# A change to a kernel

A Trainium2 kernel in Tile. Each change is traced through the code before it is run; then its result is given, and at the end why.

## The inputs

From the reference program:

~~~python
kernel_name = 'mk_decoder_preln_d1_seqx_r2_2d5325'
~~~

The reference program's inputs, by name, type and shape:

~~~text
x: float32 [4, 2048, 512]
ctx_1024: float32 [4, 128, 512]
mask_BxS2_bf1: bool [4, 128]
L0_attn_qkv_w: float32 [1536, 512]
L0_attn_qkv_b: float32 [1536]
L0_attn_out_w: float32 [512, 512]
L0_attn_out_b: float32 [512]
L0_xattn_Wq: float32 [512, 512]
L0_xattn_bq: float32 [512]
L0_xattn_Wk: float32 [512, 512]
L0_xattn_bk: float32 [512]
L0_xattn_Wv: float32 [512, 512]
L0_xattn_bv: float32 [512]
L0_xattn_Wo: float32 [512, 512]
L0_xattn_bo: float32 [512]
L0_ffn_Win: float32 [512, 64]
L0_ffn_bin_: float32 [64]
L0_ffn_W1: float32 [64, 16]
L0_ffn_b1: float32 [64, 16]
L0_ffn_W2: float32 [64, 16]
L0_ffn_b2: float32 [64]
L0_ffn_Wout: float32 [64, 512]
L0_ffn_bout: float32 [512]
~~~

## The kernel

This version passes the check below. Parts that the changes do not touch are left out, as marked.

~~~python
import math
from contextlib import ExitStack
import concourse.bass as bass
import concourse.tile as tile
from concourse import mybir
from concourse.masks import make_identity
from concourse._compat import with_exitstack
F32 = mybir.dt.float32
F32R = mybir.dt.float32r
AF = mybir.ActivationFunctionType
ALU = mybir.AluOpType
AX = mybir.AxisListType
PSUM = bass.MemoryType.PSUM
DRAM = bass.MemoryType.DRAM
P = 128
EPS = 1e-5
MASKED_BIAS = -10000.0
MASK_FILL = -1e8
@with_exitstack
def decoder_layer(
    ctx: ExitStack,
    tc: tile.TileContext,
# ... lines 23 to 29 left out
    wq_t: bass.AP,
    bq: bass.AP,
    wk_t: bass.AP,
    bk: bass.AP,
# ... lines 34 to 46 left out
):
    nc = tc.nc
    T, L, E = x.shape
    KV = ctx_t.shape[2]
    M, INNER = w1.shape
    H = 16
    D = E // H
    NC = E // P
    HC = P // D
    NB = L // P
    NT = 4
    N = NT * P
    NU = L // N
    NJ = INNER // 2
# ... lines 61 to 68 stand in the diff
    def all_partitions(src, n, name, pool, dtype=F32):
        t = pool.tile([P, n], dtype, name=name)
        nc.gpsimd.dma_start(out=t, in_=src.partition_broadcast(P))
        return t
    def per_feature(src, name, pool):
        t = pool.tile([P, NC], F32, name=name)
        with nc.allow_non_contiguous_dma(reason="a bias, once"):
            nc.gpsimd.dma_start(out=t, in_=src.rearrange("(c p) -> p c", p=P))
        return t
    def column(src):
        return src.rearrange("(m o) -> m o", o=1)
    def split3(ps, lh, ll, rh, rl, n):
        for c in range(n):
            nc.tensor.matmul(ps, lh(c), rh(c), start=(c == 0), stop=False)
            nc.tensor.matmul(ps, lh(c), rl(c), start=False, stop=False)
            nc.tensor.matmul(ps, ll(c), rh(c), start=False, stop=(c == n - 1))
    ident = const.tile([P, P], F32, name="ident")
    make_identity(nc, ident)
    neg_half = const.tile([P, NT], F32, name="neg_half")
    nc.gpsimd.memset(neg_half, -0.5)
    x1 = [dram.tile([T, P, E], F32, name=f"x1_{b}") for b in range(NB)]
    wq_d = [dram.tile([P, NC, E], F32, name=f"wq_d{i}") for i in range(2)]
    wo_d = [dram.tile([P, NC, E], F32, name=f"wo_d{i}") for i in range(2)]
    win_d = [dram.tile([P, NC, 2 * M], F32, name=f"win_d{i}") for i in range(2)]
    wout_d = [dram.tile([P, E], F32, name=f"wout_d{i}") for i in range(2)]
    kt_d = [dram.tile([E, T * KV], F32, name=f"kt_d{i}") for i in range(2)]
    kx_d = dram.tile([4, T * KV], F32, name="kx_d")
    v_d = dram.tile([KV, T, E], F32, name="v_d")
    bias_d = [dram.tile([P, E], F32, name=f"bias_d{i}") for i in range(2)]
    def layernorm(xt, pool):
        stats = pool.tile([P, NT, 6], F32, name="stats")
        mv = pool.tile([P, NT, 2], F32, name="mv")
# ... lines 101 to 107 stand in the diff
        nc.vector.scalar_tensor_tensor(shift, mv[:, :, 0], -1.0, rstd, ALU.mult, ALU.mult)
        return rstd, shift
# ... lines 110 to 120 stand in the diff
        nc.vector.tensor_tensor(dl, ps, dh, ALU.subtract)
# ... lines 122 to 132 stand in the diff
            if scale == 1.0:
                nc.scalar.copy(dh, st)
                nc.gpsimd.tensor_tensor(dl, st, dh, ALU.subtract)
            else:
                nc.scalar.mul(dh, st, scale)
                nc.vector.scalar_tensor_tensor(dl, st, scale, dh, ALU.mult, ALU.subtract)
# ... lines 139 to 148 stand in the diff
        wol = wts.tile([P, NC, E], F32R, name="wol")
        for i in range(3):
            for c in range(NC):
                cols = slice(i * E, (i + 1) * E)
                split_weight(
                    qkv_wt[c * P : (c + 1) * P, cols], wh[:, c, cols], wl[:, c, cols], SCALE if i == 0 else 1.0
                )
        bqk = all_partitions(qkv_b[0 : 2 * E], 2 * E, "bqk", wts)
        nc.vector.tensor_scalar(bqk[:, 0:E], bqk[:, 0:E], SCALE, None, ALU.mult)
        def folded(bias_v, bias_o, w, name, pool, keep=None):
            bcol = per_feature(bias_v, name + "c", two)
            bc = one.tile([P, NC, P], F32, name="bc")
            nc.vector.tensor_copy(bc, bcol.unsqueeze(2).to_broadcast([P, NC, P]))
            ps = ps_mm.tile([P, E], F32, name="mm")
            for c in range(NC):
                nc.tensor.matmul(ps, bc[:, c, :], w(c), start=(c == 0), stop=(c == NC - 1))
            b = pool.tile([P, E], F32, name=name)
            nc.gpsimd.dma_start(out=b, in_=bias_o.partition_broadcast(P))
            nc.vector.tensor_tensor(b, ps, b, ALU.add)
            return b
        def split_square(src, dst):
            raw = one.tile([P, NC, E], F32, name="raw")
            nc.sync.dma_start(out=raw, in_=src.rearrange("(c p) f -> p c f", p=P))
            for c in range(NC):
                dst(c, raw[:, c, :])
            return lambda c: raw[:, c, :]
        def to_out(c, st):
            nc.scalar.copy(woh[:, c, :], st)
# ... lines 177 to 229 stand in the diff
            nc.vector.tensor_tensor(sc, sc, mx.unsqueeze(2).to_broadcast([P, T, T, H]), ALU.subtract)
            nc.scalar.activation(sc, sc, AF.Exp)
# ... lines 232 to 281 stand in the diff
                    h = stage.tile([P, E], F32R, name="sth")
                    lo = stage.tile([P, E], F32R, name="stl")
                    split_weight(wq_t[c * P : (c + 1) * P, :], h, lo, SCALE)
                    move(nc.sync, out=wq_d[0][:, c, :], in_=h)
                    move(nc.sync, out=wq_d[1][:, c, :], in_=lo)
            elif step == 1:
                def to_dram(c, st):
                    h = stage.tile([P, E], F32R, name="sth")
                    lo = stage.tile([P, E], F32R, name="stl")
                    nc.scalar.copy(h, st)
                    nc.gpsimd.tensor_tensor(lo, st, h, ALU.subtract)
                    move(nc.sync, out=wo_d[0][:, c, :], in_=h)
                    move(nc.sync, out=wo_d[1][:, c, :], in_=lo)
                w = split_square(wo_t, to_dram)
                b = folded(bv, bo, w, "b2_cross", two)
                nc.sync.dma_start(out=bias_d[0], in_=b)
            elif step == 2:
                st = stage.tile([P, NC, 2 * M], F32, name="st512")
                for i in range(2):
                    nc.sync.dma_start(
                        out=st[:, :, i * M : (i + 1) * M], in_=win.rearrange("(c p) m -> p c m", p=P)
# ... lines 303 to 305 left out
                nc.scalar.copy(h, st)
                nc.gpsimd.tensor_tensor(lo, st, h, ALU.subtract)
                move(nc.sync, out=win_d[0], in_=h)
                move(nc.sync, out=win_d[1], in_=lo)
                st = stage.tile([P, E], F32, name="st512")
                for i in range(2):
                    nc.sync.dma_start(out=st[i * M : (i + 1) * M, :], in_=wout)
                h = stage.tile([P, E], F32R, name="sth")
                lo = stage.tile([P, E], F32R, name="stl")
                nc.scalar.copy(h, st)
                nc.gpsimd.tensor_tensor(lo, st, h, ALU.subtract)
                move(nc.sync, out=wout_d[0], in_=h)
                move(nc.sync, out=wout_d[1], in_=lo)
                bcol = two.tile([P, 1], F32, name="b2c")
                nc.gpsimd.dma_start(out=bcol[0:M], in_=column(b2))
                bc = one.tile([P, NC, P], F32, name="bc")
                nc.vector.tensor_copy(bc[0:M, 0, :], bcol[0:M].to_broadcast([M, P]))
                ps = ps_mm.tile([P, E], F32, name="mm")
                nc.tensor.matmul(ps, bc[0:M, 0, :], st[0:M, :], start=True, stop=True)
                b = two.tile([P, E], F32, name="b2_cross")
                nc.gpsimd.dma_start(out=b, in_=bout.partition_broadcast(P))
                nc.vector.tensor_tensor(b, ps, b, ALU.add)
                nc.sync.dma_start(out=bias_d[1], in_=b)
            elif step == 3:
                ct = one.tile([P, NC, T * KV], F32, name="raw")
                nc.sync.dma_start(out=ct, in_=ctx_t.rearrange("(c p) t k -> p c (t k)", p=P))
                mask8 = all_partitions(mask, T * KV, "mask8", one, mybir.dt.uint8)
                valid = one.tile([P, T * KV], F32, name="valid")
                nc.vector.tensor_copy(valid, mask8)
                bk_sb = per_feature(bk, "bk_sb", one)
                fill = stage.tile([P, T * KV], F32, name="st512")
                nc.vector.tensor_scalar(fill, valid, -1.0, -MASK_FILL, ALU.add, ALU.mult)
                h = stage.tile([P, T * KV], F32R, name="sth")
                lo = stage.tile([P, T * KV], F32R, name="stl")
                nc.vector.tensor_copy(h, fill)
                nc.vector.tensor_tensor(lo, fill, h, ALU.subtract)
                move(nc.sync, out=kx_d[0:1, :], in_=h[0:1, :])
                move(nc.sync, out=kx_d[1:2, :], in_=lo[0:1, :])
                ones = stage.tile([P, T * KV], F32R, name="sth")
                nc.vector.tensor_scalar(ones, valid, 0.0, 1.0, ALU.mult, ALU.add)
                move(nc.sync, out=kx_d[2:4, :], in_=ones[0:2, :])
                for f in range(NC):
                    wk = stage.tile([P, NC, P], F32, name="st512")
                    nc.sync.dma_start(
                        out=wk, in_=wk_t[:, f * P : (f + 1) * P].rearrange("(c p) f -> p c f", p=P)
                    )
                    ps = ps_mm.tile([P, T * KV], F32, name="mm")
                    for c in range(NC):
                        nc.tensor.matmul(ps, wk[:, c, :], ct[:, c, :], start=(c == 0), stop=(c == NC - 1))
                    kf = stage.tile([P, T * KV], F32, name="st512")
                    nc.vector.scalar_tensor_tensor(kf, ps, bk_sb[:, f : f + 1], valid, ALU.add, ALU.mult)
                    h = stage.tile([P, T * KV], F32R, name="sth")
                    lo = stage.tile([P, T * KV], F32R, name="stl")
                    nc.vector.tensor_copy(h, kf)
                    nc.gpsimd.tensor_tensor(lo, kf, h, ALU.subtract)
                    move(nc.sync, out=kt_d[0][f * P : (f + 1) * P, :], in_=h)
                    move(nc.sync, out=kt_d[1][f * P : (f + 1) * P, :], in_=lo)
                for f in range(NC):
                    wv = stage.tile([P, NC, P], F32, name="st512")
                    nc.sync.dma_start(
                        out=wv, in_=wv_t[:, f * P : (f + 1) * P].rearrange("(c p) f -> p c f", p=P)
                    )
                    ps = ps_mm.tile([P, T, P], F32, name="mm")
                    for t in range(T):
                        for c in range(NC):
                            nc.tensor.matmul(
                                ps[:, t, :],
                                ct[:, c, t * KV : (t + 1) * KV],
                                wv[:, c, :],
                                start=(c == 0),
                                stop=(c == NC - 1),
                            )
# ... lines 378 to 393 stand in the diff
    def fetched(src, shape, name, dtype=F32R):
# ... lines 395 to 407 stand in the diff
    w1_sb = wts.tile([P, NJ], F32, name="w1_sb")
    b1_sb = wts.tile([P, NJ], F32, name="b1_sb")
    w2_sb = wts.tile([P, NJ], F32, name="w2_sb")
    with nc.allow_non_contiguous_dma(reason="small weights, once"):
        for i in range(2):
            rows = slice(i * M, (i + 1) * M)
            js = slice(i * NJ, (i + 1) * NJ)
            nc.gpsimd.dma_start(out=bin2[rows, :], in_=column(bin_))
# ... lines 416 to 619 stand in the diff
    from concourse.bass_utils import run_bass_kernel_spmd
    def as_is(name):
# ... lines 622 to 627 stand in the diff
        "mask": as_is("mask_BxS2_bf1").view(np.uint8).reshape(-1),
        "qkv_wt": flipped("L0_attn_qkv_w"),
# ... lines 630 to 639 stand in the diff
        "bo": as_is("L0_xattn_bo"),
        "win": as_is("L0_ffn_Win"),
        "bin_": as_is("L0_ffn_bin_"),
        "w1": as_is("L0_ffn_W1"),
        "b1": as_is("L0_ffn_b1"),
        "w2": as_is("L0_ffn_W2"),
        "b2": as_is("L0_ffn_b2"),
        "wout": as_is("L0_ffn_Wout"),
        "bout": as_is("L0_ffn_bout"),
    }
    nc = bacc.Bacc("TRN2", target_bir_lowering=False, num_devices=1)
    arrays, args = {}, []
    for name, a in given.items():
        arrays[f"in_{name}"] = a
        args.append(
            nc.dram_tensor(f"in_{name}", a.shape, mybir.dt.from_np(a.dtype), kind="ExternalInput").ap()
# ... lines 656 to 662 stand in the diff
~~~

## The check

Each version is built for the chip and then run in the instruction-level simulator with its race detector on. The run must end, and the outputs must be finite and agree with the reference within bounds. A version can fail by a data race, a semaphore race, a deadlock, NaN or inf, wrong values, a read of memory that it has not written, or a refusal by the build. The simulator fills memory that was never written with NaN and refuses most reads of bytes that still belong to an earlier tile. Tile gives a tile its slot at its first write; tiles of one tag take their slots in the order in which the code first writes them, while other ready work may be reordered; a deadlock over slots is found when the kernel is built. The race detector takes semaphore waits and drains, with what follows from them, as order. Queue order serves between TensorE's matmuls and transposes, except in the row-tile case below; on another engine it does not order a compute instruction's write after an earlier compute instruction's read, whatever the distance. It also counts as data races, when nothing orders them, two engines on one PSUM bank and 32-partition quadrant, reads included; two matmuls from different row tiles of one tiling mode into one bank and quadrant; and two Pool instructions in which different Q7 cores both read or both write the same 16 partitions, the cores being counted from each operand's start partition. A wait on an engine's compute instruction covers its earlier compute instructions. Most reads of SBUF or PSUM bytes last written under another tensor's name are refused, padding included.

## Change 1, to the kernel above

~~~diff
--- before.py
+++ after.py
@@ -61,8 +61,6 @@
     SCALE = 1.0 / math.sqrt(D)
     const = ctx.enter_context(tc.tile_pool(name="const", bufs=1))
     dram = ctx.enter_context(tc.tile_pool(name="dram", bufs=1, space=DRAM))
-    ps_mm = ctx.enter_context(tc.tile_pool(name="ps_mm", bufs=3, space=PSUM))
-    ps_tr = ctx.enter_context(tc.tile_pool(name="ps_tr", bufs=1, space=PSUM))
     def move(eng, out, in_):
         out, in_ = (a.bitcast(F32) if a.dtype == F32R else a for a in (out, in_))
         eng.dma_start(out=out, in_=in_)
@@ -101,7 +99,7 @@
         rstd = pool.tile([P, NT], F32, name="rstd")
         shift = pool.tile([P, NT], F32, name="shift")
         for i in range(NT):
-            nc.vector.bn_stats(stats[:, i, :], xt[:, i, :])
+            nc.vector.bn_stats(stats[:, i, :], xt[i])
             nc.vector.bn_aggr(mv[:, i, :], stats[:, i, :])
         nc.vector.tensor_scalar(rstd, mv[:, :, 1], EPS, None, ALU.add)
         nc.gpsimd.tensor_tensor(rstd, rstd, neg_half, ALU.pow)
@@ -110,11 +108,11 @@
     def normalised(xt, i, rstd, shift, pool):
         xn = pool.tile([P, E], F32, name="xn")
         nc.scalar.activation(
-            xn, xt[:, i, :], AF.Identity, bias=shift[:, i : i + 1], scale=rstd[:, i : i + 1]
+            xn, xt, AF.Identity, bias=shift[:, i : i + 1], scale=rstd[:, i : i + 1]
         )
         return xn
-    def transposed(dh, dl, src):
-        ps = ps_tr.tile([P, NC, P], F32, name="tr")
+    def transposed(dh, dl, src, pool, name):
+        ps = pool.tile([P, NC, P], F32, name=name)
         for c in range(NC):
             nc.tensor.transpose(ps[:, c, :], src[:, c * P : (c + 1) * P], ident)
         nc.scalar.copy(dh, ps)
@@ -122,11 +120,14 @@
     with ExitStack() as actx:
         wts = actx.enter_context(tc.tile_pool(name="wts", bufs=1))
         stage = actx.enter_context(tc.tile_pool(name="stage", bufs=2))
-        xp = actx.enter_context(tc.tile_pool(name="xp", bufs=2))
+        xp = actx.enter_context(tc.tile_pool(name="xp", bufs=10))
         one = actx.enter_context(tc.tile_pool(name="one", bufs=1))
         two = actx.enter_context(tc.tile_pool(name="two", bufs=2))
         three = actx.enter_context(tc.tile_pool(name="three", bufs=3))
-        ps_a = actx.enter_context(tc.tile_pool(name="ps_a", bufs=4, space=PSUM))
+        ps_mm = actx.enter_context(tc.tile_pool(name="ps_mm", bufs=1, space=PSUM))
+        ps_tr = actx.enter_context(tc.tile_pool(name="ps_tr", bufs=1, space=PSUM))
+        ps_a = actx.enter_context(tc.tile_pool(name="ps_a", bufs=3, space=PSUM))
+        ps_o = actx.enter_context(tc.tile_pool(name="ps_o", bufs=2, space=PSUM))
         def split_weight(src, dh, dl, scale=1.0, use=None, rows=P, n=E):
             st = stage.tile([P, n], F32, name=f"st{n}")
             nc.sync.dma_start(out=st[:rows], in_=src)
@@ -139,10 +140,13 @@
             if use is not None:
                 use(st)
         def load(b):
-            xt = xp.tile([P, T, E], F32, name="xt")
-            nc.sync.dma_start(out=xt, in_=x[:, b * P : (b + 1) * P, :].rearrange("t p e -> p t e"))
-            return xt
-        first = load(0)
+            state[b] = dict(x=[])
+            for t in range(T):
+                xt = xp.tile([P, E], F32, name="xt")
+                nc.sync.dma_start(out=xt, in_=x[t, b * P : (b + 1) * P, :])
+                state[b]["x"].append(xt)
+        state = {}
+        load(0)
         wh = wts.tile([P, NC, 3 * E], F32R, name="wh")
         wl = wts.tile([P, NC, 3 * E], F32R, name="wl")
         woh = wts.tile([P, NC, E], F32R, name="woh")
@@ -177,53 +181,63 @@
             nc.gpsimd.tensor_tensor(wol[:, c, :], st, woh[:, c, :], ALU.subtract)
         w = split_square(out_wt, to_out)
         b1_self = folded(qkv_b[2 * E : 3 * E], out_b, w, "b1_self", wts)
-        def self_attention(b, xt):
-            rstd, shift = layernorm(xt, two)
-            k = two.tile([P, T, E], F32, name="k")
-            v = two.tile([P, 6, E], F32, name="v")
-            vs = [v[:, 0, :], v[:, 1, :], v[:, 3, :], v[:, 4, :]]
-            sc = two.tile([P, T, T, H], F32, name="sc")
-            for t in range(T - 1):
-                nc.gpsimd.memset(sc[:, t, t + 1 :, :], MASKED_BIAS)
-            for t in range(T):
-                xn = normalised(xt, t, rstd, shift, two)
-                nc.gpsimd.tensor_tensor(xt[:, t, :], xt[:, t, :], b1_self, ALU.add)
-                xh = three.tile([P, NC, P], F32R, name="xh")
-                xl = three.tile([P, NC, P], F32R, name="xl")
-                transposed(xh, xl, xn)
-                q = two.tile([P, E], F32, name="q")
-                for i, dst in enumerate((q, k[:, t, :], vs[t])):
-                    ps = ps_a.tile([P, E], F32, name="mma")
-                    cols = slice(i * E, (i + 1) * E)
-                    split3(
-                        ps,
-                        lambda c: xh[:, c, :],
-                        lambda c: xl[:, c, :],
-                        lambda c: wh[:, c, cols],
-                        lambda c: wl[:, c, cols],
-                        NC,
-                    )
-                    if i == 2:
-                        nc.scalar.copy(dst, ps)
-                    else:
-                        nc.vector.tensor_tensor(dst, ps, bqk[:, cols], ALU.add)
-                for s0 in range(0, t + 1, 2):
-                    n = min(2, t + 1 - s0)
-                    prod = two.tile([P, 2, E], F32, name="prod")
-                    nc.vector.tensor_tensor(
-                        prod[:, :n, :],
-                        k[:, s0 : s0 + n, :],
-                        q.unsqueeze(1).to_broadcast([P, n, E]),
-                        ALU.mult,
-                    )
-                    nc.vector.tensor_reduce(
-                        sc[:, t, s0 : s0 + n, :],
-                        prod[:, :n, :].rearrange("p s (h d) -> p s h d", d=D),
-                        AX.X,
-                        ALU.add,
-                    )
-            nc.gpsimd.tensor_tensor(v[:, 2, :], v[:, 3, :], v[:, 4, :], ALU.add)
-            nc.gpsimd.tensor_tensor(v[:, 5, :], v[:, 1, :], v[:, 2, :], ALU.add)
+        def statistics(b):
+            state[b]["ln"] = layernorm(state[b]["x"], two)
+        def front(b, t):
+            s = state[b]
+            rstd, shift = s["ln"]
+            xn = normalised(s["x"][t], t, rstd, shift, two)
+            nc.gpsimd.tensor_tensor(s["x"][t], s["x"][t], b1_self, ALU.add)
+            xh = three.tile([P, NC, P], F32R, name="xh")
+            xl = three.tile([P, NC, P], F32R, name="xl")
+            transposed(xh, xl, xn, ps_tr, "trx")
+            s[t] = (xh, xl)
+        def scores(b, t):
+            s = state[b]
+            if t == 0:
+                s["k"] = two.tile([P, T, E], F32, name="k")
+                s["v"] = two.tile([P, 6, E], F32, name="v")
+                s["sc"] = two.tile([P, T, T, H], F32, name="sc")
+                for i in range(T - 1):
+                    nc.gpsimd.memset(s["sc"][:, i, i + 1 :, :], MASKED_BIAS)
+            k, v, sc = s["k"], s["v"], s["sc"]
+            xh, xl = s[t]
+            q = two.tile([P, E], F32, name="q")
+            for i, dst in enumerate((q, k[:, t, :], v[:, (0, 1, 3, 4)[t], :])):
+                ps = ps_a.tile([P, E], F32, name="mma")
+                cols = slice(i * E, (i + 1) * E)
+                split3(
+                    ps,
+                    lambda c: xh[:, c, :],
+                    lambda c: xl[:, c, :],
+                    lambda c: wh[:, c, cols],
+                    lambda c: wl[:, c, cols],
+                    NC,
+                )
+                if i == 2:
+                    nc.scalar.copy(dst, ps)
+                else:
+                    nc.vector.tensor_tensor(dst, ps, bqk[:, cols], ALU.add)
+            for s0 in range(0, t + 1, 2):
+                n = min(2, t + 1 - s0)
+                prod = two.tile([P, 2, E], F32, name="prod")
+                nc.vector.tensor_tensor(
+                    prod[:, :n, :],
+                    k[:, s0 : s0 + n, :],
+                    q.unsqueeze(1).to_broadcast([P, n, E]),
+                    ALU.mult,
+                )
+                nc.vector.tensor_reduce(
+                    sc[:, t, s0 : s0 + n, :],
+                    prod[:, :n, :].rearrange("p s (h d) -> p s h d", d=D),
+                    AX.X,
+                    ALU.add,
+                )
+            if t == T - 1:
+                nc.gpsimd.tensor_tensor(v[:, 2, :], v[:, 3, :], v[:, 4, :], ALU.add)
+                nc.gpsimd.tensor_tensor(v[:, 5, :], v[:, 1, :], v[:, 2, :], ALU.add)
+        def softmax(b):
+            sc = state[b]["sc"]
             mx = two.tile([P, T, H], F32, name="mx")
             sm = two.tile([P, T, H], F32, name="sm")
             nc.vector.tensor_reduce(mx, sc.rearrange("p t s h -> p t h s"), AX.X, ALU.max)
@@ -232,50 +246,49 @@
             nc.vector.tensor_reduce(sm, sc.rearrange("p t s h -> p t h s"), AX.X, ALU.add)
             nc.vector.reciprocal(sm, sm)
             nc.vector.tensor_tensor(sc, sc, sm.unsqueeze(2).to_broadcast([P, T, T, H]), ALU.mult)
-            for t in range(T):
-                at = two.tile([P, E], F32, name="at")
-                def weighted(eng, dst, s, slot, n=1):
-                    eng.tensor_tensor(
-                        dst.rearrange("p s (h d) -> p (s h) d", d=D),
-                        v[:, slot : slot + n, :].rearrange("p s (h d) -> p (s h) d", d=D),
-                        sc[:, t, s : s + n]
-                        .rearrange("p s h -> p (s h)")
-                        .unsqueeze(2)
-                        .to_broadcast([P, n * H, D]),
-                        ALU.mult,
-                    )
-                if t < 2:
-                    pr = two.tile([P, 2, E], F32, name="prg")
-                    eng = nc.gpsimd
-                    weighted(eng, pr[:, 0:1, :], 0, 0)
-                    weighted(eng, pr[:, 1:2, :], 1, 5 if t == 0 else 1)
-                    eng.tensor_tensor(at, pr[:, 0, :], pr[:, 1, :], ALU.add)
-                    if t == 1:
-                        pr = two.tile([P, 2, E], F32, name="prg")
-                        weighted(eng, pr[:, 0:1, :], 2, 2)
-                        eng.tensor_tensor(at, at, pr[:, 0, :], ALU.add)
-                else:
-                    eng = nc.vector
-                    pr = two.tile([P, 2, E], F32, name="prod")
-                    pr2 = two.tile([P, 2, E], F32, name="prod")
-                    weighted(eng, pr, 0, 0, 2)
-                    weighted(eng, pr2, 2, 3, 2)
-                    eng.tensor_tensor(pr, pr, pr2, ALU.add)
-                    eng.tensor_tensor(at, pr[:, 0, :], pr[:, 1, :], ALU.add)
-                ah = two.tile([P, NC, P], F32R, name="ah")
-                al = two.tile([P, NC, P], F32R, name="al")
-                transposed(ah, al, at)
-                ps = ps_a.tile([P, E], F32, name="mma")
-                split3(
-                    ps,
-                    lambda c: ah[:, c, :],
-                    lambda c: al[:, c, :],
-                    lambda c: woh[:, c, :],
-                    lambda c: wol[:, c, :],
-                    NC,
+        def attend(b, t):
+            s = state[b]
+            v, sc, xt = s["v"], s["sc"], s["x"][t]
+            def weighted(eng, dst, i, slot, n=1):
+                eng.tensor_tensor(
+                    dst.rearrange("p s (h d) -> p (s h) d", d=D),
+                    v[:, slot : slot + n, :].rearrange("p s (h d) -> p (s h) d", d=D),
+                    sc[:, t, i : i + n]
+                    .rearrange("p s h -> p (s h)")
+                    .unsqueeze(2)
+                    .to_broadcast([P, n * H, D]),
+                    ALU.mult,
                 )
-                nc.vector.tensor_tensor(xt[:, t, :], ps, xt[:, t, :], ALU.add)
-            nc.scalar.dma_start(out=x1[b].rearrange("t p e -> p t e"), in_=xt)
+            at = two.tile([P, 1, E], F32, name="at")
+            if t < 2:
+                eng = nc.gpsimd
+                weighted(eng, at, 0, 0)
+                for i, slot in ((1, 5),) if t == 0 else ((1, 1), (2, 2)):
+                    pr = two.tile([P, 1, E], F32, name="prg")
+                    weighted(eng, pr, i, slot)
+                    eng.tensor_tensor(at, at, pr, ALU.add)
+            else:
+                eng = nc.vector
+                pr = two.tile([P, 2, E], F32, name="prod")
+                pr2 = two.tile([P, 2, E], F32, name="prod")
+                weighted(eng, pr, 0, 0, 2)
+                weighted(eng, pr2, 2, 3, 2)
+                eng.tensor_tensor(pr, pr, pr2, ALU.add)
+                eng.tensor_tensor(at[:, 0, :], pr[:, 0, :], pr[:, 1, :], ALU.add)
+            ah = two.tile([P, NC, P], F32R, name="ah")
+            al = two.tile([P, NC, P], F32R, name="al")
+            transposed(ah, al, at[:, 0, :], ps_tr, "tra")
+            ps = ps_o.tile([P, E], F32, name="mmo")
+            split3(
+                ps,
+                lambda c: ah[:, c, :],
+                lambda c: al[:, c, :],
+                lambda c: woh[:, c, :],
+                lambda c: wol[:, c, :],
+                NC,
+            )
+            nc.vector.tensor_tensor(xt, ps, xt, ALU.add)
+            nc.sync.dma_start(out=x1[b][t], in_=xt)
         def prepare_b(step):
             if step == 0:
                 for c in range(NC):
@@ -378,16 +391,35 @@
                     vf = stage.tile([P, T, P], F32, name="st512")
                     nc.scalar.copy(vf, ps)
                     nc.sync.dma_start(out=v_d[:, :, f * P : (f + 1) * P], in_=vf)
-        for b in range(NB):
-            xt = first if b == 0 else load(b)
-            self_attention(b, xt)
-            prepare_b(b - 1)
+        statistics(0)
+        front(0, 0)
+        for b in range(NB + 1):
+            if b + 1 < NB:
+                load(b + 1)
+            for t in range(T):
+                if b < NB:
+                    if t + 1 < T:
+                        front(b, t + 1)
+                    elif b + 1 < NB:
+                        front(b + 1, 0)
+                    scores(b, t)
+                    if t == 1 and b + 1 < NB:
+                        statistics(b + 1)
+                if b > 0:
+                    attend(b - 1, t)
+            if b < NB:
+                softmax(b)
+                prepare_b(b)
     wts = ctx.enter_context(tc.tile_pool(name="wts2", bufs=1))
-    xp = ctx.enter_context(tc.tile_pool(name="xp2", bufs=2))
     xtp = ctx.enter_context(tc.tile_pool(name="xtp", bufs=3))
     one = ctx.enter_context(tc.tile_pool(name="one2", bufs=1))
     two = ctx.enter_context(tc.tile_pool(name="two2", bufs=2))
-    three = ctx.enter_context(tc.tile_pool(name="three2", bufs=3))
+    six = ctx.enter_context(tc.tile_pool(name="six2", bufs=6))
+    four = ctx.enter_context(tc.tile_pool(name="four2", bufs=4))
+    ps_mm = ctx.enter_context(tc.tile_pool(name="ps_mm2", bufs=1, space=PSUM))
+    ps_s = ctx.enter_context(tc.tile_pool(name="ps_s", bufs=2, space=PSUM))
+    ps_o = ctx.enter_context(tc.tile_pool(name="ps_o2", bufs=1, space=PSUM))
+    ps_tr = ctx.enter_context(tc.tile_pool(name="ps_tr2", bufs=1, space=PSUM))
     ps_st = ctx.enter_context(tc.tile_pool(name="ps_st", bufs=1, space=PSUM))
     ps_av = ctx.enter_context(tc.tile_pool(name="ps_av", bufs=1, space=PSUM))
     drot = ctx.enter_context(tc.tile_pool(name="drot", bufs=3, space=DRAM))
@@ -395,13 +427,253 @@
         t = wts.tile(shape, dtype, name=name)
         move(nc.sync, out=t, in_=src)
         return t
+    sel = wts.tile([P, NC, D], F32, name="sel")
+    nc.gpsimd.memset(sel, 0.0)
+    for f in range(NC):
+        nc.gpsimd.memset(sel[:, f, f : f + 1], 1.0)
+    NQ = 3
+    qs = [wts.tile([3 * D + 4, HC, N], F32R, name=f"qs{i}") for i in range(NQ)]
+    for i in range(NQ):
+        nc.vector.memset(qs[i][3 * D : 3 * D + 2].bitcast(F32), 1.0)
+    units = [(t, u) for t in range(T) for u in range(NU)]
+    US = [dict() for _ in units]
+    keys = {}
+    def fetch_keys(t, f):
+        cols = slice(t * KV, (t + 1) * KV)
+        k = one.tile([3 * D + 4, HC, KV], F32R, name=f"ks{f}")
+        for i, src in enumerate((kt_d[0], kt_d[0], kt_d[1])):
+            move(
+                nc.scalar,
+                out=k[i * D : (i + 1) * D],
+                in_=src[f * P : (f + 1) * P, cols].rearrange("(d h) k -> d h k", h=HC),
+            )
+        move(nc.scalar, out=k[3 * D :], in_=kx_d[:, cols].unsqueeze(1).to_broadcast([4, HC, KV]))
+        keys[t, f] = k
+    def front(n, i, tiles, ln, dst):
+        rstd, shift = ln
+        xn = normalised(tiles[i], i, rstd, shift, two)
+        cols = slice(i * P, (i + 1) * P)
+        transposed(dst[0][:, :, cols], dst[1][:, :, cols], xn, ps_tr, "tr")
+    def pair():
+        return xtp.tile([P, NC, N], F32R, name="xh"), xtp.tile([P, NC, N], F32R, name="xl")
+    def queries(n, f):
+        xh, xl = US[n]["xt"]
+        fs = slice(f * P, (f + 1) * P)
+        ps = ps_mm.tile([P, N], F32, name="mm")
+        split3(
+            ps,
+            lambda c: wqh[:, c, fs],
+            lambda c: wql[:, c, fs],
+            lambda c: xh[:, c, :],
+            lambda c: xl[:, c, :],
+            NC,
+        )
+        q = one.tile([P, 2, N], F32R, name="q")
+        nc.scalar.activation(q[:, 0, :], ps, AF.Identity, bias=bq_sb[:, f : f + 1])
+        nc.vector.scalar_tensor_tensor(
+            q[:, 1, :], ps, bq_sb[:, f : f + 1], q[:, 0, :], ALU.add, ALU.subtract
+        )
+        q_d = drot.tile([2, P, N], F32, name="q_d", bufs=8)
+        move(nc.sync, out=q_d.rearrange("r p n -> p r n"), in_=q)
+        US[n][f] = q_d
+    def fetch_queries(n, f):
+        q_s = qs[(n * NC + f) % NQ]
+        by_d = US[n][f].rearrange("r (d h) n -> (r d) h n", h=HC)
+        move(nc.sync, out=q_s[0 : 2 * D], in_=by_d)
+        move(nc.sync, out=q_s[2 * D : 3 * D], in_=by_d[0:D])
+    def maxima(n, f):
+        t, u = units[n]
+        q_s = qs[(n * NC + f) % NQ]
+        k_s = keys[t, f]
+        mx = two.tile([P, HC, NT], F32, name="mx")
+        for i in range(NT):
+            ps = ps_s.tile([P, HC, KV], F32, name="mms")
+            for j in range(HC):
+                nc.tensor.matmul(
+                    ps[:, j, :],
+                    q_s[0 : 3 * D + 2, j, i * P : (i + 1) * P],
+                    k_s[0 : 3 * D + 2, j, :],
+                    start=True,
+                    stop=True,
+                )
+            nc.vector.tensor_reduce(mx[:, :, i], ps, AX.X, ALU.max, negate=True)
+        tr = ps_s.tile([P, HC, KV], F32, name="mms")
+        nm = HC * NT
+        nc.tensor.transpose(tr[0:nm, 0, :], mx.rearrange("p j i -> p (j i)"), ident)
+        mh = one.tile([nm, P], F32R, name="mh")
+        ml = one.tile([nm, P], F32R, name="ml")
+        nc.scalar.copy(mh, tr[0:nm, 0, :])
+        nc.vector.tensor_tensor(ml, tr[0:nm, 0, :], mh, ALU.subtract)
+        for i, src in enumerate((mh, ml)):
+            r = 3 * D + 2 + i
+            move(nc.sync, out=q_s[r : r + 1].rearrange("o j (i n) -> o (j i) n", n=P), in_=src)
+    def values(n, f):
+        t, u = units[n]
+        s = US[n]
+        q_s = qs[(n * NC + f) % NQ]
+        k_s = keys[t, f]
+        if f == 0:
+            s["sum"] = ps_av.tile([P, N], F32, name="psum")
+            s["pa"] = []
+        pav = ps_av.tile([P, N], F32, name="pav")
+        pts = []
+        for j in range(HC):
+            st = ps_st.tile([P, N], F32, name="st")
+            nc.tensor.matmul(st, k_s[:, j, :], q_s[:, j, :], start=True, stop=True)
+            pt = six.tile([P, N], F32, name="pt")
+            nc.scalar.activation(pt, st, AF.Exp)
+            pts.append(pt)
+        for j in range(HC):
+            h = f * HC + j
+            nc.tensor.matmul(
+                pav[j * D : (j + 1) * D, :],
+                v2[:, t, h * D : (h + 1) * D],
+                pts[j],
+                start=True,
+                stop=True,
+            )
+        for j in range(HC):
+            nc.tensor.matmul(
+                s["sum"][j * D : (j + 1) * D, :],
+                sel[:, f, :],
+                pts[j],
+                start=(f == 0),
+                stop=(f == NC - 1),
+            )
+        pa = four.tile([P, N], F32, name="pa", bufs=6)
+        nc.scalar.copy(pa, pav)
+        s["pa"].append(pa)
+    def inverse_sums(n):
+        s = US[n]
+        sm = one.tile([P, N], F32, name="sm")
+        nc.scalar.copy(sm, s["sum"])
+        s_d = drot.tile([P, N], F32, name="s_d")
+        r_d = drot.tile([HC, NC, N], F32, name="r_d")
+        nc.sync.dma_start(out=s_d, in_=sm)
+        K = HC * NC * N // P // HC
+        rs = two.tile([P, HC, K], F32, name="rs")
+        wide = "j f (s k) -> (f s) j k"
+        nc.sync.dma_start(
+            out=rs, in_=s_d.rearrange("(j m) n -> j m n", j=HC)[:, 0:NC, :].rearrange(wide, k=K)
+        )
+        nc.vector.reciprocal(rs, rs)
+        nc.sync.dma_start(out=r_d.rearrange(wide, k=K), in_=rs)
+        s["rb"] = r_d
+    def reload(n, half):
+        t, u = units[n]
+        s = US[n]
+        s.setdefault("x2", [])
+        for i in (2 * half, 2 * half + 1):
+            xt = four.tile([P, E], F32, name="x2", bufs=6)
+            nc.sync.dma_start(out=xt, in_=x1[u * NT + i][t])
+            nc.gpsimd.tensor_tensor(xt, xt, b2_cross, ALU.add)
+            s["x2"].append(xt)
+    def divide(n):
+        s = US[n]
+        ah, al = s["at"] = pair()
+        for f in range(NC):
+            if f % 2 == 0:
+                rb = one.tile([P, 2, N], F32, name="rb")
+                for j in range(HC):
+                    nc.sync.dma_start(
+                        out=rb[j * D : (j + 1) * D],
+                        in_=s["rb"][j : j + 1, f : f + 2].to_broadcast([D, 2, N]),
+                    )
+            pa = s["pa"][f]
+            nc.gpsimd.tensor_tensor(pa, pa, rb[:, f % 2, :], ALU.mult)
+            nc.scalar.copy(ah[:, f, :], pa)
+            nc.gpsimd.tensor_tensor(al[:, f, :], pa, ah[:, f, :], ALU.subtract)
+    def project(n, i):
+        s = US[n]
+        ah, al = s["at"]
+        cols = slice(i * P, (i + 1) * P)
+        ps = ps_o.tile([P, E], F32, name="mmo")
+        split3(
+            ps,
+            lambda c: ah[:, c, cols],
+            lambda c: al[:, c, cols],
+            lambda c: woh2[:, c, :],
+            lambda c: wol2[:, c, :],
+            NC,
+        )
+        xt = s["x2"][i]
+        nc.vector.tensor_tensor(xt, ps, xt, ALU.add)
+    def mlp_front(n):
+        s = US[n]
+        s["ln3"] = layernorm(s["x2"], two)
+        dst = pair()
+        for i in range(NT):
+            front(n, i, s["x2"], s["ln3"], dst)
+            nc.gpsimd.tensor_tensor(s["x2"][i], s["x2"][i], b3_mlp, ALU.add)
+        s["x3"] = dst
+    def mlp(n):
+        s = US[n]
+        xh, xl = s["x3"]
+        ps = ps_o.tile([P, N], F32, name="mmo")
+        split3(
+            ps,
+            lambda c: winh[:, c, :],
+            lambda c: winl[:, c, :],
+            lambda c: xh[:, c, :],
+            lambda c: xl[:, c, :],
+            NC,
+        )
+        sv = one.tile([P, N], F32, name="sm")
+        nc.scalar.activation(sv, ps, AF.Identity, bias=bin2)
+        g = two.tile([P, N], F32, name="g")
+        for j in range(NJ):
+            w = slice(j, j + 1)
+            h = two.tile([P, N], F32, name="h")
+            nc.scalar.activation(h, sv, AF.Relu, bias=b1_sb[:, w], scale=w1_sb[:, w])
+            if j == 0:
+                nc.vector.tensor_scalar(g, h, w2_sb[:, w], None, ALU.mult)
+            else:
+                nc.vector.scalar_tensor_tensor(g, h, w2_sb[:, w], g, ALU.mult, ALU.add)
+        gh = one.tile([P, N], F32R, name="gh")
+        gl = one.tile([P, N], F32R, name="gl")
+        nc.scalar.copy(gh, g)
+        nc.gpsimd.tensor_tensor(gl, g, gh, ALU.subtract)
+        s["g"] = (gh, gl)
+    def mlp_out(n):
+        t, u = units[n]
+        s = US[n]
+        gh, gl = s["g"]
+        for i in range(NT):
+            cols = slice(i * P, (i + 1) * P)
+            ps = ps_o.tile([P, E], F32, name="mmo")
+            split3(ps, lambda c: gh[:, cols], lambda c: gl[:, cols], lambda c: wouth, lambda c: woutl, 1)
+            xt = s["x2"][i]
+            nc.vector.tensor_tensor(xt, ps, xt, ALU.add)
+            r0 = u * N + i * P
+            nc.sync.dma_start(out=out[t, r0 : r0 + P, :], in_=xt)
+    NN = len(units)
+    def ln2_load(n):
+        t, u = units[n]
+        s = US[n]
+        s["xin"] = []
+        for i in range(NT):
+            xt = four.tile([P, E], F32, name="xin")
+            nc.sync.dma_start(out=xt, in_=x1[u * NT + i][t])
+            s["xin"].append(xt)
+    def ln2(n, half):
+        s = US[n]
+        if half == 0:
+            s["ln2"] = layernorm(s["xin"], two)
+            s["xt"] = pair()
+        for i in (2 * half, 2 * half + 1):
+            front(n, i, s["xin"], s["ln2"], s["xt"])
+    ln2_load(0)
+    ln2(0, 0)
+    ln2(0, 1)
     wqh, wql = (fetched(wq_d[i], [P, NC, E], f"wq{i}") for i in range(2))
     bq_sb = per_feature(bq, "bq_sb", wts)
     nc.vector.tensor_scalar(bq_sb, bq_sb, SCALE, None, ALU.mult)
+    for f in range(NC):
+        fetch_keys(0, f)
     v2 = fetched(v_d, [KV, T, E], "v2", F32)
     b2_cross = fetched(bias_d[0], [P, E], "b2_cross", F32)
+    woh2, wol2 = (fetched(wo_d[i], [P, NC, E], f"wo{i}") for i in range(2))
     b3_mlp = fetched(bias_d[1], [P, E], "b3_mlp", F32)
-    woh2, wol2 = (fetched(wo_d[i], [P, NC, E], f"wo{i}") for i in range(2))
     winh, winl = (fetched(win_d[i], [P, NC, 2 * M], f"win{i}") for i in range(2))
     wouth, woutl = (fetched(wout_d[i], [P, E], f"wout{i}") for i in range(2))
     bin2 = wts.tile([P, 1], F32, name="bin2")
@@ -416,204 +688,45 @@
             nc.gpsimd.dma_start(out=w1_sb[rows, :], in_=w1[:, js])
             nc.gpsimd.dma_start(out=b1_sb[rows, :], in_=b1[:, js])
             nc.gpsimd.dma_start(out=w2_sb[rows, :], in_=w2[:, js])
-    sel = wts.tile([P, NC, D], F32, name="sel")
-    nc.gpsimd.memset(sel, 0.0)
-    nc.gpsimd.memset(sel[:, 0, :], 1.0)
-    nc.gpsimd.memset(sel[:, 0, 1:NC], 0.0)
-    for f in range(1, NC):
-        nc.gpsimd.memset(sel[:, f, f : f + 1], 1.0)
-    NQ = 3
-    qs = [wts.tile([3 * D + 4, HC, N], F32R, name=f"qs{i}") for i in range(NQ)]
-    for i in range(NQ):
-        nc.vector.memset(qs[i][3 * D : 3 * D + 2].bitcast(F32), 1.0)
-    def fetch_keys(t):
-        ks = []
-        cols = slice(t * KV, (t + 1) * KV)
-        for f in range(NC):
-            k = one.tile([3 * D + 4, HC, KV], F32R, name=f"ks{f}")
-            for i, src in enumerate((kt_d[0], kt_d[0], kt_d[1])):
-                move(
-                    nc.sync,
-                    out=k[i * D : (i + 1) * D],
-                    in_=src[f * P : (f + 1) * P, cols].rearrange("(h d) k -> d h k", d=D),
-                )
-            move(
-                nc.sync,
-                out=k[3 * D :], in_=kx_d[:, cols].unsqueeze(1).to_broadcast([4, HC, KV])
-            )
-            ks.append(k)
-        return ks
-    def layernorm_t(xt):
-        rstd, shift = layernorm(xt, two)
-        xh = xtp.tile([P, NC, N], F32R, name="xh")
-        xl = xtp.tile([P, NC, N], F32R, name="xl")
-        for i in range(NT):
-            xn = normalised(xt, i, rstd, shift, two)
-            cols = slice(i * P, (i + 1) * P)
-            transposed(xh[:, :, cols], xl[:, :, cols], xn)
-        return xh, xl
-    def unit(t, u, ks, count):
-        xt = xp.tile([P, NT, E], F32, name="xt")
-        for i in range(NT):
-            nc.sync.dma_start(out=xt[:, i, :], in_=x1[u * NT + i][t])
-        xh, xl = layernorm_t(xt)
-        for i in range(NT):
-            nc.gpsimd.tensor_tensor(xt[:, i, :], xt[:, i, :], b2_cross, ALU.add)
-        pa = one.tile([P, NC, N], F32, name="pa")
-        psum = ps_av.tile([P, N], F32, name="psum")
-        for f in range(NC):
-            q_s = qs[(count * NC + f) % NQ]
-            fs = slice(f * P, (f + 1) * P)
-            ps = ps_mm.tile([P, N], F32, name="mm")
-            split3(
-                ps,
-                lambda c: wqh[:, c, fs],
-                lambda c: wql[:, c, fs],
-                lambda c: xh[:, c, :],
-                lambda c: xl[:, c, :],
-                NC,
-            )
-            qh = two.tile([P, N], F32R, name="qh")
-            ql = two.tile([P, N], F32R, name="ql")
-            nc.scalar.activation(qh, ps, AF.Identity, bias=bq_sb[:, f : f + 1])
-            nc.vector.scalar_tensor_tensor(ql, ps, bq_sb[:, f : f + 1], qh, ALU.add, ALU.subtract)
-            for i, src in enumerate((qh, ql, qh)):
-                for j in range(HC):
-                    move(
-                        nc.sync,
-                        out=q_s[i * D : (i + 1) * D, j, :], in_=src[j * D : (j + 1) * D, :]
-                    )
-            mx = two.tile([P, HC, NT], F32, name="mx")
-            for i in range(NT):
-                ps = ps_mm.tile([P, HC, KV], F32, name="mm")
-                for j in range(HC):
-                    nc.tensor.matmul(
-                        ps[:, j, :],
-                        q_s[0 : 3 * D + 2, j, i * P : (i + 1) * P],
-                        ks[f][0 : 3 * D + 2, j, :],
-                        start=True,
-                        stop=True,
-                    )
-                nc.vector.tensor_reduce(mx[:, :, i], ps, AX.X, ALU.max, negate=True)
-            tr = ps_tr.tile([P, NC, P], F32, name="tr")
-            nm = HC * NT
-            nc.tensor.transpose(tr[0:nm, 0, :], mx.rearrange("p j i -> p (j i)"), ident)
-            mh = two.tile([nm, P], F32R, name="mh")
-            ml = two.tile([nm, P], F32R, name="ml")
-            nc.scalar.copy(mh, tr[0:nm, 0, :])
-            nc.vector.tensor_tensor(ml, tr[0:nm, 0, :], mh, ALU.subtract)
-            for i, src in enumerate((mh, ml)):
-                r = 3 * D + 2 + i
-                move(
-                    nc.sync,
-                    out=q_s[r : r + 1].rearrange("o j (i n) -> o (j i) n", n=P),
-                    in_=src,
-                )
-            pav = ps_av.tile([P, N], F32, name="pav")
-            pts = []
-            for g in range(HC // 2):
-                st = ps_st.tile([P, 2, N], F32, name="st")
-                for j in range(2):
-                    nc.tensor.matmul(
-                        st[:, j, :], ks[f][:, g * 2 + j, :], q_s[:, g * 2 + j, :], start=True, stop=True
-                    )
-                pt = three.tile([P, 2, N], F32, name="pt")
-                nc.scalar.activation(pt, st, AF.Exp)
-                pts.append(pt)
-            for j in range(HC):
-                h = f * HC + j
-                nc.tensor.matmul(
-                    pav[j * D : (j + 1) * D, :],
-                    v2[:, t, h * D : (h + 1) * D],
-                    pts[j // 2][:, j % 2, :],
-                    start=True,
-                    stop=True,
-                )
-            for j in range(HC):
-                nc.tensor.matmul(
-                    psum[j * D : (j + 1) * D, :],
-                    sel[:, f, :],
-                    pts[j // 2][:, j % 2, :],
-                    start=(f == 0),
-                    stop=(f == NC - 1),
-                )
-            nc.scalar.copy(pa[:, f, :], pav)
-        sm = one.tile([P, N], F32, name="sm")
-        nc.scalar.copy(sm, psum)
-        s_d = drot.tile([HC, NC, N], F32, name="s_d")
-        r_d = drot.tile([HC, NC, N], F32, name="r_d")
-        for j in range(HC):
-            nc.sync.dma_start(out=s_d[j], in_=sm[j * D : j * D + NC, :])
-        rs = two.tile([P, HC * NC * N // P], F32, name="rs")
-        wide = dict(p=P)
-        nc.sync.dma_start(out=rs, in_=s_d.rearrange("j f n -> (j f n)").rearrange("(p m) -> p m", **wide))
-        nc.vector.reciprocal(rs, rs)
-        nc.sync.dma_start(out=r_d.rearrange("j f n -> (j f n)").rearrange("(p m) -> p m", **wide), in_=rs)
-        ah = xtp.tile([P, NC, N], F32R, name="xh")
-        al = xtp.tile([P, NC, N], F32R, name="xl")
-        for g in range(NC // 2):
-            fs = slice(g * 2, g * 2 + 2)
-            rb = two.tile([P, 2, N], F32, name="rb")
-            for j in range(HC):
-                nc.sync.dma_start(
-                    out=rb[j * D : (j + 1) * D],
-                    in_=r_d[j : j + 1, fs, :].to_broadcast([D, 2, N]),
-                )
-            nc.gpsimd.tensor_tensor(pa[:, fs, :], pa[:, fs, :], rb, ALU.mult)
-            nc.scalar.copy(ah[:, fs, :], pa[:, fs, :])
-            nc.vector.tensor_tensor(al[:, fs, :], pa[:, fs, :], ah[:, fs, :], ALU.subtract)
-        for i in range(NT):
-            cols = slice(i * P, (i + 1) * P)
-            ps = ps_mm.tile([P, E], F32, name="mm")
-            split3(
-                ps,
-                lambda c: ah[:, c, cols],
-                lambda c: al[:, c, cols],
-                lambda c: woh2[:, c, :],
-                lambda c: wol2[:, c, :],
-                NC,
-            )
-            nc.vector.tensor_tensor(xt[:, i, :], ps, xt[:, i, :], ALU.add)
-        xh, xl = layernorm_t(xt)
-        for i in range(NT):
-            nc.gpsimd.tensor_tensor(xt[:, i, :], xt[:, i, :], b3_mlp, ALU.add)
-        ps = ps_mm.tile([P, N], F32, name="mm")
-        split3(
-            ps,
-            lambda c: winh[:, c, :],
-            lambda c: winl[:, c, :],
-            lambda c: xh[:, c, :],
-            lambda c: xl[:, c, :],
-            NC,
-        )
-        s = one.tile([P, N], F32, name="sm")
-        nc.scalar.activation(s, ps, AF.Identity, bias=bin2)
-        g = two.tile([P, N], F32, name="g")
-        for j in range(NJ):
-            w = slice(j, j + 1)
-            h = two.tile([P, N], F32, name="h")
-            nc.scalar.activation(h, s, AF.Relu, bias=b1_sb[:, w], scale=w1_sb[:, w])
-            if j == 0:
-                nc.vector.tensor_scalar(g, h, w2_sb[:, w], None, ALU.mult)
-            else:
-                nc.vector.scalar_tensor_tensor(g, h, w2_sb[:, w], g, ALU.mult, ALU.add)
-        gh = one.tile([P, N], F32R, name="gh")
-        gl = one.tile([P, N], F32R, name="gl")
-        nc.scalar.copy(gh, g)
-        nc.vector.tensor_tensor(gl, g, gh, ALU.subtract)
-        for i in range(NT):
-            cols = slice(i * P, (i + 1) * P)
-            ps = ps_mm.tile([P, E], F32, name="mm")
-            split3(ps, lambda c: gh[:, cols], lambda c: gl[:, cols], lambda c: wouth, lambda c: woutl, 1)
-            nc.vector.tensor_tensor(xt[:, i, :], ps, xt[:, i, :], ALU.add)
-            r0 = u * N + i * P
-            nc.sync.dma_start(out=out[t, r0 : r0 + P, :], in_=xt[:, i, :])
-    count = 0
-    for t in range(T):
-        ks = fetch_keys(t)
-        for u in range(NU):
-            unit(t, u, ks, count)
-            count += 1
+    last = NN * NC
+    for step in range(-6, last + 12):
+        def at(ahead):
+            k = step + ahead
+            return divmod(k, NC) if 0 <= k < last else (None, None)
+        def starts(ahead):
+            n, f = at(ahead)
+            return n if f == 0 else None
+        n, f = at(0)
+        if n is not None:
+            maxima(n, f)
+        n, f = at(-1)
+        if n is not None:
+            values(n, f)
+            t, u = units[n]
+            if u == NU - 1 and t + 1 < T:
+                fetch_keys(t + 1, f)
+        n, f = at(1)
+        if n is not None:
+            fetch_queries(n, f)
+        n, f = at(6)
+        if n is not None:
+            queries(n, f)
+        for ahead, do in (
+            (-11, (mlp_out,)),
+            (-10, (mlp,)),
+            (-9, (mlp_front,)),
+            (-8, (lambda n: project(n, 2), lambda n: project(n, 3))),
+            (-7, (lambda n: reload(n, 1), lambda n: project(n, 0), lambda n: project(n, 1))),
+            (-6, (divide, lambda n: reload(n, 0))),
+            (-5, (inverse_sums,)),
+            (7, (lambda n: ln2(n, 1),)),
+            (8, (lambda n: ln2(n, 0),)),
+            (9, (ln2_load,)),
+        ):
+            n = starts(ahead)
+            if n is not None and not (ahead > 0 and n == 0):
+                for d in do:
+                    d(n)
 def kernel(**inputs):
     import numpy as np
     import concourse.bacc as bacc
@@ -622,6 +735,10 @@
         return np.ascontiguousarray(inputs[name])
     def flipped(name):
         return np.ascontiguousarray(np.transpose(np.asarray(inputs[name])))
+    def by_d(a):
+        a = np.asarray(a)
+        lead = a.shape[:-1]
+        return np.ascontiguousarray(np.swapaxes(a.reshape(*lead, 4, 4, 32), -1, -2).reshape(*lead, 512))
     given = {
         "x": as_is("x"),
         "ctx_t": np.ascontiguousarray(np.transpose(np.asarray(inputs["ctx_1024"]), (2, 0, 1))),
@@ -630,10 +747,10 @@
         "qkv_b": as_is("L0_attn_qkv_b"),
         "out_wt": flipped("L0_attn_out_w"),
         "out_b": as_is("L0_attn_out_b"),
-        "wq_t": flipped("L0_xattn_Wq"),
-        "bq": as_is("L0_xattn_bq"),
-        "wk_t": flipped("L0_xattn_Wk"),
-        "bk": as_is("L0_xattn_bk"),
+        "wq_t": by_d(flipped("L0_xattn_Wq")),
+        "bq": by_d(as_is("L0_xattn_bq")),
+        "wk_t": by_d(flipped("L0_xattn_Wk")),
+        "bk": by_d(as_is("L0_xattn_bk")),
         "wv_t": flipped("L0_xattn_Wv"),
         "bv": as_is("L0_xattn_bv"),
         "wo_t": flipped("L0_xattn_Wo"),
@@ -656,7 +773,7 @@
         )
     shape = given["x"].shape
     args.append(nc.dram_tensor("out_0", shape, F32, kind="ExternalOutput").ap())
-    with tile.TileContext(nc) as tc:
+    with tile.TileContext(nc, schedule_with_timeline_sim=True) as tc:
         decoder_layer(tc, *args)
     r = run_bass_kernel_spmd(nc, [arrays], core_ids=[0])
     return r.results[0]["out_0"]
~~~

### Trace

1. The hunks, in order.
 - The outer `ps_mm` and `ps_tr` pools go.
 - `layernorm`, `normalised` and `transposed` take a list of tiles, one tile, and a pool with a tag.
 - Phase 1 pools: `xp` goes to 10 buffers, and PSUM pools become `ps_mm` 1, `ps_tr` (tags "trx" and "tra"), `ps_a` 3, `ps_o` 2.
 - `load` makes four [P,E] tiles, and self-attention splits into `statistics`, `front`, `scores`, `softmax`, `attend`.
 - The block loop is pipelined over NB+1 trips.
 - Phase 2 gets new pools, `sel`, `fetch_keys`, and queries through DRAM (`q_d`).
 - `unit` is cut into stages run by a step loop.
 - Host side: `by_d` permutes Wq, bq, Wk, bk. The context gets `schedule_with_timeline_sim=True`.

2. Sizes. `by_d` fixes E=512, so D=32, NC=4, HC=4. `(0, 1, 3, 4)[t]` and NT give T=4. A one-bank `[P, T * KV]` tile gives KV=128. The old `prepare_b(b - 1)` had to reach step 3, so NB is at least 5. L divides by 512, so NB≥8 and NU≥2.

3. PSUM banks. Phase 1: mm 1, trx 1, tra 1, mma 3, mmo 2, which is 8. Phase 2: mm 1, mms 2, mmo 1, tr 1, st 1, psum 1, pav 1, which is 8. Each tile is 2 KiB, one bank. The Trainium skill gives 8 banks per partition, so both phases fit exactly, because the first set closes with `actx`.

4. SBUF in phase 1. `xt` goes from 2×8192 to 10×2048, +4096. `prg` goes from 2×4096 to 2×2048, −4096. `at` keeps 2048 per buffer. The net is zero.

5. SBUF in phase 2, bytes, with the weights pool unchanged.
 - Before: xp 16384, xtp 49152, one 22528 (ks 8192, pa 8192, sm 2048, gh/gl 4096), two 31744, three 12288. Total 132096.
 - After: xtp 49152, one 23552 (ks 8192, q 4096, mh/ml 1024, sm 2048, rb 4096, gh/gl 4096), two 13312 (xn, g and h 4096 each, rs 512, mx 128, small ones 384), six 12288, four 32768 (pa 12288, x2 12288, xin 8192). Total 131072.
 - The new version is 1024 smaller, so space does not refuse it.

6. Phase 1 slots of `xt`. Can ten slots deadlock with three blocks named? In trip b, `load(b + 1)` wants tiles while blocks b−1 and b hold 8. Two fit. The third waits for the store in `attend(b-1, 0)`, the fourth for `attend(b-1, 1)`. `statistics(b + 1)` is written before `attend(b-1, 1)` and needs all four. Besides the constants `woh`, `wol` and `ident`, `attend(b-1, 1)` reads only v, sc, x of b−1 and tags at, prg, ah, al, tra, mmo. None of those is first written by anything that depends on `statistics(b + 1)`. There is no cycle; the blocked load is only delayed.

7. Other phase 1 tags. k, v, sc have two buffers: block b−2 ended its `attend` in trip b−1, before `scores(b, 0)`. rstd and shift hold b and b+1 at t=1, two. xh/xl hold t and t+1, of three. `pr` and `pr2` take both `prod` slots, and both are freed before the next `scores`. On the last trip, b=NB, only `attend(NB-1, t)` runs. `prepare_b(b)` covers 0..3 and does nothing after.

8. Values in `attend`. For t=0 the terms are slot 0 and slot 5 (v1+v2+v3) with the weight of s=1, as before. For t=1 they are slots 0, 1 and 2, as before. Pool does these elementwise on SBUF tiles from partition 0, so each core keeps its own 16 partitions.

9. Does the head permutation agree on both sides? Feature d·4+h of each 128 block holds head h, element d, for both Q and K. `"r (d h) n -> (r d) h n"` merges, since 32·4·N equals P·N. Rows 0–31 hold qh, 32–63 ql, 64–95 qh. Keys load kt0, kt0, kt1 as `"(d h) k -> d h k"`. The products are qh·kh, ql·kh, qh·kl, the old three. Wv and Wo stay in (h d) order, which `h * D` expects.

10. Rows 96–97 come from the ones memset, 98–99 from `maxima`. `maxima` reads only `0 : 3 * D + 2`, so 98–99 are written before `values` reads all 100. Buffer k%3 is filled in step k−1, read in steps k and k+1, and refilled for k+3 in step k+2. The same buffer is never asked for early.

11. `fetch_keys(t + 1, f)` follows the last `values` on ks{f}; the next `maxima` on that f is three steps later.

12. The `psum` tag has one buffer. `values(n+1, 0)` runs in step 4n+5, and `inverse_sums(n)` comes later in the same step. Does the first write of the new tile close a cycle? The releasing line is `nc.scalar.copy(sm, s["sum"])`. It needs the sums finished in step 4n+4 and a `sm` slot, last used by `mlp(n-2)` in step 4n+2. `mlp(n-2)` needs its own projection, the `mmo` bank and gh/gl freed by `mlp_out(n-3)`, all independent of `values(n+1, ...)`. The copy is ready work, so the matmul waits and proceeds. The four blocked `pt` tiles fit in six.

13. `pa` has six: four of unit n plus `values(n+1, 0)` and `values(n+1, 1)` before `divide(n)` in step 4n+6. Six exactly; the next comes in step 4n+7. `x2` has six: four of n plus `reload(n+1, 0)` in step 4n+10; `mlp_out(n)` precedes `reload(n+1, 1)` in step 4n+11. `xin` has four, done in step 4n−7, reloaded in 4n−5.

14. `xtp` has three pairs. An ln2 pair lives in steps 4m−8 to 4m−3, a divide pair in 4m+6 to 4m+8, an MLP pair in 4m+9 to 4m+10. At step 4r there are ln2 of r+2 and r+1 and divide of r−2: three. At 4r+1 the queries of r+1 end before `mlp_front(r-2)`. At 4r+2 `mlp` comes before `divide` in the tuple. The count never exceeds three.

15. Does the new `sel` leave zeros that become inf? Rows 4–31 of each quadrant now sum to 0, but `[:, 0:NC, :]` takes only rows 0–3, row f holding head f·4+j. K is 16, and `"j f (s k) -> (f s) j k"` merges because 32·16 = N. The reciprocal sees only true sums, and `divide` reads `r_d` in that same j, f order.

16. PSUM order and operands. `start=(f == 0)` clears only the quadrant each j writes, in a bank of its own. The Trainium skill says the clear is per bank and written quadrants, so groups j do not disturb each other. In `maxima` each matmul is whole, so cleared bits lose no data. The ScalarE and VectorE reads of `tr` are chained through `mh`. Pool's compute touches only SBUF, for example pa, rb, ah, g, gh. Every VectorE add has at most one PSUM input.

17. First and last steps. Step −6 issues `queries(0, 0)` after the prologue `ln2(0, ...)`; step −5 loads unit 1, and steps −4 and −3 normalise it before its queries in −2. The last `mlp_out` is at step last+7, inside `last + 12`. `wqh`, `v2` and the biases are fetched before the loop.

18. No fault was found. The riskiest access is the one-buffer `psum` rewrite ahead of its reader; `nc.scalar.copy(sm, s["sum"])` closes it, since it waits on nothing later. What remains open is the builder's handling of `bufs=` on a tile and of the timeline argument, which no printed line decides. The forecast is a pass.

Verdict before the run: it passes the check (chance of passing: 86 in 100).

### Result

The version passed the check.

## Why change 1 passed

A near version deadlocked:

~~~text
DeadlockException: Deadlock detected!
Tile x2_8276 (needed by I-8277, InstDMACopy from kernel.py::568) is waiting for a slot of tag 'x2' (without tag= or offset=, a tile's tag is its name) of pool 'four2' (bufs=6); all of that tag's slots are held by x2_7787, x2_7790, x2_7793, x2_7796, x2_8270, x2_8273.
Tile mmo_8715 (needed by I-8716, InstMatmult from kernel.py::80) is waiting for a slot of tag 'mmo' (without tag= or offset=, a tile's tag is its name) of pool 'ps_o2' (bufs=1); all of that tag's slots are held by mmo_8701.
[cut]
~~~

From that version to this one:

~~~diff
--- before.py
+++ after.py
@@ -560,9 +560,9 @@
         nc.sync.dma_start(out=r_d.rearrange(wide, k=K), in_=rs)
         s["rb"] = r_d
-    def reload(n):
+    def reload(n, half):
         t, u = units[n]
         s = US[n]
-        s["x2"] = []
-        for i in range(NT):
+        s.setdefault("x2", [])
+        for i in (2 * half, 2 * half + 1):
             xt = four.tile([P, E], F32, name="x2", bufs=6)
             nc.sync.dma_start(out=xt, in_=x1[u * NT + i][t])
@@ -690,5 +690,5 @@
             nc.gpsimd.dma_start(out=w2_sb[rows, :], in_=w2[:, js])
     last = NN * NC
-    for step in range(-6, last + 13):
+    for step in range(-6, last + 12):
         def at(ahead):
             k = step + ahead
@@ -713,14 +713,14 @@
             queries(n, f)
         for ahead, do in (
-            (-5, (inverse_sums, reload)),
-            (-6, (divide,)),
-            (-7, (lambda n: project(n, 0), lambda n: project(n, 1))),
+            (-11, (mlp_out,)),
+            (-10, (mlp,)),
+            (-9, (mlp_front,)),
             (-8, (lambda n: project(n, 2), lambda n: project(n, 3))),
-            (-9, (mlp_front,)),
-            (-10, (mlp,)),
-            (-12, (mlp_out,)),
+            (-7, (lambda n: reload(n, 1), lambda n: project(n, 0), lambda n: project(n, 1))),
+            (-6, (divide, lambda n: reload(n, 0))),
+            (-5, (inverse_sums,)),
+            (7, (lambda n: ln2(n, 1),)),
+            (8, (lambda n: ln2(n, 0),)),
             (9, (ln2_load,)),
-            (8, (lambda n: ln2(n, 0),)),
-            (7, (lambda n: ln2(n, 1),)),
         ):
             n = starts(ahead)
@@ -774,5 +774,5 @@
     shape = given["x"].shape
     args.append(nc.dram_tensor("out_0", shape, F32, kind="ExternalOutput").ap())
-    with tile.TileContext(nc) as tc:
+    with tile.TileContext(nc, schedule_with_timeline_sim=True) as tc:
         decoder_layer(tc, *args)
     r = run_bass_kernel_spmd(nc, [arrays], core_ids=[0])
~~~

The easiest place to break was tag `x2`: six slots, four tiles per unit, and a unit's tiles stay live until `mlp_out` stores them. The near version loaded all four of unit n+1 in step 4n+9, while unit n held four. Two fitted. The third waited for `mlp_out(n)`, which stood at -12, in step 4n+12, after both `project` entries in the tuple.

Ahead of it in that same step stood `project(n+1, 2)`. Its `nc.vector.tensor_tensor(xt, ps, xt, ALU.add)` reads that third tile, so the only `mmo` bank could not be released, and `mlp_out(n)` needs the same tag later in write order.

The message fits: `x2_8276` waits behind four older and two newer tiles. `mmo_8701`, likely `project(n+1, 2)`, holds the bank, and `mmo_8715`, likely `project(n+1, 3)`, waits.

The passing version reloads in halves. `lambda n: reload(n, 0)` takes the two free slots in step 4n+10. In step 4n+11 `(-11, (mlp_out,))` comes first in the tuple, ahead of both `reload(n, 1)` and the first `project` of n+1. Nothing `mlp_out(n)` needs then depends on a later `x2` tile. The deciding rule, first writes of one tag in code order, is stated with the check.

On a chip. No chip run of this version is shown, and a pass in the simulator leaves that open.

The trace in hindsight. The forecast was right. Step 13 decided it: six `x2` slots, with "`mlp_out(n)` precedes `reload(n+1, 1)` in step 4n+11". It did not join that count to the single `mmo` bank, the other half of the near version's cycle, and step 18 ranked the `psum` rewrite as riskier. The space totals, the bank counts and the step numbers recount as written. The pass settles the doubt left in step 18, that the builder accepts `bufs=` on a tile and `schedule_with_timeline_sim=True`. Whether the timeline argument alone matters to the deadlock was not run.

To carry over. When a software pipeline keeps tiles of one tag across stages, check that the stage releasing the old unit's slots is written before any stage of the next unit that needs those slots while holding another tag the releasing stage also needs.
